# A change to a kernel

A Trainium2 kernel in raw Bass. Each change is traced through the code before it is run; then its result is given, and at the end why.

## The inputs

From the reference program:

~~~python
kernel_name = 'mk_cond_resid_d2_seqx_r2_a4591e'
_drawn_inputs = setup_inputs
def setup_inputs(seed: int=0):
    np.random.seed(seed)
    _w = jnp.asarray
    def _rec_inputs():
        import jax
        import jax.numpy as jnp
        _rk = jax.random.key(seed)
        x = -7.109e-05 + 0.9999 * jax.random.normal(jax.random.fold_in(_rk, 1), (8, 512, 2048), jnp.float32)
        _lenS = 512 - jax.random.randint(jax.random.fold_in(_rk, 7), (8,), 0, max(1, 512 // 4) + 1, jnp.int32)
        _lenS2 = 512 - jax.random.randint(jax.random.fold_in(_rk, 8), (8,), 0, max(1, 512 // 4) + 1, jnp.int32)
        itok_B_0_15 = jax.random.randint(jax.random.fold_in(_rk, 11), (8,), 0, 16, jnp.int32)
        itok_B_9_3973 = jax.random.randint(jax.random.fold_in(_rk, 12), (8,), 9, 1987, jnp.int32)
        return (x, itok_B_0_15, itok_B_9_3973)
    x, itok_B_0_15, itok_B_9_3973 = _rec_inputs()
    def _L0_cond_setup():
        import jax, jax.numpy as jnp
        import numpy as np
        MAX_LORAS = 16
        IN, OUT = (2048, 2048)
        B, S = (8, 1024)
        key = jax.random.key(seed)
        k1, k2, k3 = jax.random.split(key, 3)
        x = jax.random.normal(k1, (B, S, IN), dtype=jnp.float32)
        adapter_ids = jax.random.randint(k2, (B,), 0, MAX_LORAS)
        weight = jax.random.normal(k3, (MAX_LORAS, OUT, IN), dtype=jnp.float32) * 0.02
        return {'x': x, 'adapter_ids': adapter_ids, 'weight': weight}
    _L0_cond_all = _L0_cond_setup()
    _L0_cond_in = {k: v for k, v in _L0_cond_all.items() if k in ('weight',)}
    del _L0_cond_all
    def _L1_cond_setup():
        import jax, jax.numpy as jnp
        import numpy as np
        from jax import lax
        B, E, T = (32, 256, 2048)
        K = 5
        PAD = (K - 1) // 2
        key = jax.random.key(seed)
        k1, k2, k3 = jax.random.split(key, 3)
        x = jax.random.normal(k1, (B, E, T), dtype=jnp.float32)
        length = jax.random.randint(k2, (B,), 1, T + 1, dtype=jnp.int64)
        conv_w = jax.random.normal(k3, (1, 1, K), dtype=jnp.float32) * (1.0 / np.sqrt(K))
        return {'x': x, 'length': length, 'conv_w': conv_w}
    _L1_cond_all = _L1_cond_setup()
    _L1_cond_in = {k: v for k, v in _L1_cond_all.items() if k in ('conv_w',)}
    del _L1_cond_all
    return {'x': x, 'itok_B_0_15': itok_B_0_15, 'itok_B_9_3973': itok_B_9_3973, 'L0_cond_weight': _L0_cond_in['weight'], 'L1_cond_conv_w': _L1_cond_in['conv_w']}
def setup_inputs(seed=0):
    import zlib
    import numpy as np
    out = dict(_drawn_inputs(seed))
    spreads = {}
    factors = {'L1_cond_conv_w': 4.09}
    for name, (base, spread) in spreads.items():
        noise = np.random.default_rng([zlib.crc32(name.encode()), seed]).standard_normal(out[name].shape)
        drawn = base * np.exp(spread * noise) if base else spread * noise
        out[name] = jnp.asarray(drawn.astype(out[name].dtype))
    for name, factor in factors.items():
        out[name] = (out[name] * factor).astype(out[name].dtype)
    return out
~~~

## The kernel

This version passes the check below. Parts that the changes do not touch are left out, as marked.

~~~python
from contextlib import ExitStack
import concourse.bass as bass
from concourse import mybir
ALU = mybir.AluOpType
ACT = mybir.ActivationFunctionType
AX_X = mybir.AxisListType.X
F32 = mybir.dt.float32
F32R = mybir.dt.float32r
BF16 = mybir.dt.bfloat16
I32 = mybir.dt.int32
P = 128
BLK = 32
QUADS = P // BLK
ROWS = 512
HALF = 256
ORDER = [("C", 0, 0), ("C", 0, 1), ("C", 0, 2), ("C", 0, 3), ("P", 2, 0), ("P", 2, 1),
# ... lines 17 to 28 stand in the diff
X_HI = [("u", 0), ("u", 1), ("u", 2), ("u", 3), ("P", 2), ("P", 1), ("P", 4), ("P", 5), ("P", 6), ("P", 3), ("P", 7)]
X_LO_POOL = [("P", 2), ("P", 1), ("P", 4)]
X_LO_DVE = [("u", 0), ("u", 1), ("u", 2), ("u", 3), ("P", 5), ("P", 6), ("P", 3), ("P", 7)]
S_ORDER = [S1, S3, S2, S4]
S_NAMES = ["S1", "S3", "S2", "S4"]
def lora_gate_program(nc, x, adapter_ids, lengths, weight, conv_w, out):
    B, S, D = x.shape
    ADAPTERS, OUT_DIM, _ = weight.shape
    TAPS = conv_w.shape[-1]
    PAD = (TAPS - 1) // 2
    assert S == ROWS and OUT_DIM == D and D == 4 * ROWS
    CHUNKS = OUT_DIM // ROWS
    ST = S // P
    PAIRS = CHUNKS // 2
    N = B * PAIRS
    PAIR_COLS = 2 * ROWS
    ZS = 4
    RAWS = 6
    LOAD_INC = 16 * QUADS
# ... lines 48 to 83 stand in the diff
        return len(X_LO_POOL) * b + X_LO_POOL.index(what) + 1
    def x_los_dve(b, what):
        return len(X_LO_DVE) * b + X_LO_DVE.index(what) + 1
    def sums_made(b, name):
        return len(S_NAMES) * b + S_NAMES.index(name) + 1
    T_ORDER = [(1, 0), (1, 1), (2, 0), (2, 1), (3, 0), (3, 1), (4, 0), (4, 1)]
    def ts_made(n, r, v):
        return len(T_ORDER) * n + T_ORDER.index((r, v)) + 1
    def row_sums(b):
        return 12 * (b + 1)
    with ExitStack() as ctx:
        def sb(name, shape, dt=F32):
            return ctx.enter_context(nc.sbuf_tensor(name, shape, dt))
        def sem(name):
            return ctx.enter_context(nc.semaphore(name))
        with nc.sbuf_tensor("xs32", [P, 14, 4, HALF], F32) as xs32:
# ... lines 100 to 103 left out
        ring_hi = sb("ring_hi", [P, RING, 2 * ROWS], F32R)
        ring_lo = sb("ring_lo", [P, RING, 2 * ROWS], F32R)
        wblk = sb("wblk", [P, 4, 4, ROWS])
        wcl = sb("wcl", [P, 8, ROWS])
        raw = [sb(f"raw{i}", [P, ZS, HALF]) for i in range(RAWS)]
# ... lines 109 to 126 left out
        psum = ctx.enter_context(nc.psum_tensor("psum", [P, 4, 2, ROWS], F32))
# ... lines 128 to 131 left out
        raw_loaded = [sem(f"raw_loaded{i}") for i in range(RAWS)]
        turned = sem("turned")
        t_made = sem("t_made")
        s_made = sem("s_made")
        hi_ready = sem("hi_ready")
        lo_pool = sem("lo_pool")
# ... lines 138 to 141 left out
        unit_used = sem("unit_used")
        acc_read = sem("acc_read")
        residual_loaded = [[sem(f"residual_loaded{p}{h}") for h in range(2)] for p in range(PAIRS)]
# ... lines 145 to 152 left out
        stored = [[sem(f"stored{p}{h}") for h in range(2)] for p in range(PAIRS)]
# ... lines 154 to 159 left out
            return area32(u)
        def chunk_cols(n, c):
            m = PAIRS * (n % PAIRS) + c
            return slice(m * ROWS, (m + 1) * ROWS)
# ... lines 164 to 173 stand in the diff
            def load(name, source):
                s = PIECE[name]
# ... lines 176 to 183 stand in the diff
                load(("w", n, c, g, z), w_v[bass.ds(adapter, 1), PAIRS * (n % PAIRS) + c, z, g])
            def load_residual(b, p):
                if b == 0 and p == 1:
                    sp.wait_ge(setup_steps, SETUP_STEPS)
                for h in (1, 0):
                    if b > 0:
                        sp.wait_ge(stored[p][h], b * 16)
                    sp.dma_start(x1[:, 2 * h:2 * h + 2, p * PAIR_COLS:(p + 1) * PAIR_COLS],
                                 res_v[bass.ds(b, 1), p, h].rearrange("n p t j -> (n p) t j")
# ... lines 193 to 212 stand in the diff
                    load_residual(b, 0)
                if p == PAIRS - 1 and n + 1 < N:
                    for g in (1, 0):
                        for z in range(ZS):
                            load_x(b + 1, g, z)
                    adapter = adapter_of(b + 1)
# ... lines 219 to 228 left out
            for p in range(PAIRS):
                for h in range(2):
                    sp.wait_ge(stored[p][h], B * 16)
        @block.vector
        def _(dve):
# ... lines 234 to 238 left out
            def prepare_lengths():
# ... lines 240 to 257 left out
            def prepare_band():
                term = x1[:, 1, PAIR_COLS:PAIR_COLS + 3 * P].rearrange("p (n m) -> p n m", n=3)
                distance = x1[:, 0, PAIR_COLS:PAIR_COLS + 3 * P].rearrange("p (n m) -> p n m", n=3)
                dve.wait_ge(iota_ready, 2)
                chain(nc.vector.tensor_scalar(band[:, :, :], distance, 0.0, taps[:, 0:1],
                                              ALU.is_equal, ALU.mult))
                for j in range(1, TAPS):
                    chain(nc.vector.tensor_scalar(term, distance, float(j), taps[:, j:j + 1],
                                                  ALU.is_equal, ALU.mult))
                    chain(nc.vector.tensor_tensor(band[:, :, :], band[:, :, :], term, ALU.add))
            def turn(name, to):
# ... lines 269 to 297 stand in the diff
                if b > 0:
                    dve.wait_ge(unit_used, used(PAIRS * b - 1, ("P", 6, 1) if z >= ZS // 2 else ("P", 5, 1)))
                rows = slice(z % 2 * P, (z % 2 + 1) * P)
                at = A21 if z >= ZS // 2 else A11
                turn(("x", b, 0, z), xs32[:, at:at + 2].rearrange("p a j r -> p (a j) r")[:, :, rows])
            def lo_plain_x(b, u):
                dve.wait_ge(x_hi_ready, x_his(b, ("u", u)))
                ks = slice(2 * u, 2 * u + 2)
                nc.vector.tensor_tensor(xc_lo[:, ks, :].rearrange("p k r -> p (k r)"), x_staged(u),
                                        xc_hi[:, ks, :].rearrange("p k r -> p (k r)").bitcast(F32),
                                        ALU.subtract).then_inc(x_lo_dve, 1)
            def lo_x(b, r, source):
                hi, lo = AREA[r]
                dve.wait_ge(x_hi_ready, x_his(b, ("P", r)))
                nc.vector.tensor_tensor(area(lo), area32(source), area(hi).bitcast(F32),
                                        ALU.subtract).then_inc(x_lo_dve, 1)
            def lo_x5(b):
                dve.wait_ge(x_lo_pool, x_los_pool(b, ("P", 2)))
                dve.wait_ge(s_made, sums_made(b, "S4"))
                lo_x(b, 5, S1)
            def sum_x(b, name, a, c, op):
                to = S_ORDER[S_NAMES.index(name)]
                nc.vector.tensor_tensor(area32(to), area32(a), area32(c), op).then_inc(s_made, 1)
            def make_s1(b):
                if b > 0:
                    dve.wait_ge(unit_used, used(PAIRS * b - 1, ("P", 3, 1)))
                dve.wait_ge(turned, turns("x", b, 0, ZS - 1))
                sum_x(b, "S1", A21, A22, ALU.add)
            def make_s32(b):
                if b > 0:
                    dve.wait_ge(unit_used, used(PAIRS * b - 1, ("P", 7, 1)))
                sum_x(b, "S3", A11, A21, ALU.subtract)
                dve.wait_ge(s_made, sums_made(b, "S3"))
                sum_x(b, "S2", S1, A11, ALU.subtract)
            def make_s4(b):
                dve.wait_ge(s_made, sums_made(b, "S2"))
                sum_x(b, "S4", A12, S2, ALU.subtract)
# ... lines 335 to 341 stand in the diff
                nc.vector.tensor_tensor(wblk_half(to, v), wblk_half(a, v), wblk_half(c, v),
                                        ALU.subtract).then_inc(t_made, 1)
            def make_t1(n, v):
                dve.wait_ge(turned, turns("w", n, 1, 0, ZS - 1))
                dve.wait_ge(lo_dve, dve_los(n, ("P", 1, v)))
                make_t(n, 1, v)
            def make_t2(n, v):
                dve.wait_ge(lo_dve, dve_los(n, ("P", 5, v)))
                make_t(n, 2, v)
            def make_t3(n, v):
                dve.wait_ge(t_made, ts_made(n, 1, v))
                make_t(n, 3, v)
            def make_t4(n, v):
                dve.wait_ge(lo_pool, pool_los(n, ("P", 3, v)))
                dve.wait_ge(t_made, ts_made(n, 3, v))
                make_t(n, 4, v)
            def add(n, name, acc, h, c, after=None):
                p = n % PAIRS
                dve.wait_ge(residual_loaded[p][h], (n // PAIRS + 1) * 16)
                if after is not None:
                    dve.wait_ge(acc_read, reads(n, after))
                part_of = x1[:, 2 * h:2 * h + 2, chunk_cols(n, c)]
                nc.vector.tensor_tensor(part_of, psum[:, acc], part_of, ALU.add).then_inc(acc_read, 1)
            def add_cl21(n):
                dve.wait_ge(unit_used, used(n, ("C", 0, 3)))
# ... lines 367 to 391 stand in the diff
            def masked_sums(b, tiles, after):
                n = PAIRS * b + PAIRS - 1
                first = dve.value_load(start_i[0:1, b:b + 1], min_val=0, max_val=D - ROWS)
                dve.wait_ge(acc_read, reads(n, after))
                for t in tiles:
# ... lines 397 to 399 left out
                    nc.vector.scalar_tensor_tensor(
# ... lines 401 to 403 left out
                        accum_out=part[:, t, CHUNKS - 1:CHUNKS]).then_inc(masked_summed, 1)
            def row_means(b):
                dve.wait_ge(row_summed, row_sums(b))
                dve.wait_ge(masked_summed, ST * (b + 1))
# ... lines 408 to 411 left out
                nc.vector.tensor_reduce(mean[:, 1:ST + 1], weighed[:, :, :], AX_X, ALU.add).then_inc(mean_ready, 1)
            def finish_pair(n):
                add_b21(n)
                if n % PAIRS == PAIRS - 1:
# ... lines 416 to 462 stand in the diff
                add_e1(n)
                if p == 0:
                    lo_x(b, 6, S2)
                make_t3(n, 0)
                make_t3(n, 1)
                add_g11(n)
                if p == 0:
                    lo_x(b, 3, S4)
                    lo_x(b, 7, S3)
                if ahead:
                    for z in range(ZS):
                        turn_plain_x(b + 1, z)
# ... lines 475 to 482 stand in the diff
                make_t4(n, 0)
                make_t4(n, 1)
                if ahead:
                    lo_plain_x(b + 1, 0)
                    lo_plain_x(b + 1, 1)
                    make_s1(b + 1)
                if n + 1 < N:
                    turn_blocks(n + 1, 0)
                add_s3(n)
                if n + 1 < N:
# ... lines 493 to 500 stand in the diff
                    lo_plain_x(b + 1, 2)
            finish_pair(N - 1)
            assert step[0] == SETUP_STEPS
        @block.scalar
        def _(act):
            def load_head(name, source):
                s = PIECE[name]
# ... lines 508 to 520 stand in the diff
                elif u[1] == 3:
# ... lines 522 to 532 stand in the diff
                nc.scalar.copy(area(AREA[r][0]), area32(source)).then_inc(x_hi_ready, 1)
            def round_x2(b):
                act.wait_ge(x_lo_dve, x_los_dve(b, ("u", 0)))
                act.wait_ge(turned, turns("x", b, 0, ZS - 1))
                round_x(2, A12)
            def round_x1(b):
                act.wait_ge(x_lo_dve, x_los_dve(b, ("u", 2)))
                round_x(1, A11)
            def round_x4(b):
                if b > 0:
                    act.wait_ge(unit_used, used(PAIRS * b - 1, ("P", 4, 1)))
                round_x(4, A22)
            def round_x5(b):
                act.wait_ge(s_made, sums_made(b, "S2"))
                act.wait_ge(x_lo_pool, x_los_pool(b, ("P", 1)))
                round_x(5, S1)
            def round_x6(b):
                act.wait_ge(x_lo_pool, x_los_pool(b, ("P", 4)))
                act.wait_ge(s_made, sums_made(b, "S2"))
                round_x(6, S2)
            def round_x3(b):
                act.wait_ge(s_made, sums_made(b, "S4"))
                act.wait_ge(x_lo_dve, x_los_dve(b, ("P", 5)))
                round_x(3, S4)
            def round_x7(b):
                act.wait_ge(s_made, sums_made(b, "S3"))
                round_x(7, S3)
            summed = [0]
            def row_sum(n, c, h, after):
                m = PAIRS * (n % PAIRS) + c
                if m == CHUNKS - 1:
                    return
                act.wait_ge(acc_read, reads(n, after))
                for t in range(2 * h, 2 * h + 2):
                    if summed[0] > 0:
                        act.wait_ge(row_summed, summed[0])
                    nc.scalar.activation(junk[:, 1, :], x1[:, t, chunk_cols(n, c)], ACT.Copy,
                                         accum_out=part[:, t, m:m + 1]).then_inc(row_summed, 1)
                    summed[0] += 1
            def open_gate(b):
                act.wait_ge(conv_ready, b + 1)
                nc.scalar.activation(gate[:, :], psum[:, EPS, 0, 0:ST], ACT.Sigmoid).then_inc(gate_read, 1)
                act.wait_ge(gate_read, b + 1)
                nc.scalar.add(gate1[:, :], gate[:, :], 1.0).then_inc(gate_ready, 1)
# ... lines 577 to 580 left out
                nc.scalar.mul(x1[:, t, cols], x1[:, t, cols], gate1[:, t:t + 1]).then_inc(scaled, 1)
                scalings[0] += 1
            def store(b, p, h):
# ... lines 584 to 621 stand in the diff
                if p == 0:
                    round_x1(b)
                if closing:
# ... lines 625 to 634 left out
                if closing:
                    scale(0, 1)
                    store(b - 1, 0, 0)
                if closing:
# ... lines 639 to 646 stand in the diff
                    scale(1, 2)
                round_w(n, ("C", 1, 0))
                if closing:
# ... lines 650 to 686 left out
        def _(pool):
            distance = x1[:, 0, PAIR_COLS:PAIR_COLS + 3 * P].rearrange("p (n m) -> p n m", n=3)
            for n, shift in enumerate((0, -P, P)):
                last = nc.gpsimd.iota(distance[:, n, :], pattern=[[-1, P]], base=shift + PAD,
                                      channel_multiplier=1, allow_small_or_imprecise_dtypes=True)
            last.then_inc(iota_ready, 1)
            nc.gpsimd.iota(column[:, :], pattern=[[1, ROWS]], base=0, channel_multiplier=0,
                           allow_small_or_imprecise_dtypes=True).then_inc(iota_ready, 1)
            def lo_w(n, u):
                g = unit(n, u)
# ... lines 697 to 703 stand in the diff
                hi, lo = AREA[r]
                pool.wait_ge(x_hi_ready, x_his(b, ("P", r)))
                nc.gpsimd.tensor_tensor(area(lo), area32(source), area(hi).bitcast(F32),
                                        ALU.subtract).then_inc(x_lo_pool, 1)
            for n in range(N):
# ... lines 709 to 714 stand in the diff
                lo_w(n, ("P", 2, 0))
                if p == 0:
                    pool.wait_ge(x_lo_dve, x_los_dve(b, ("u", 3)))
                    lo_x(b, 1, A11)
# ... lines 719 to 734 left out
        def _(pe):
            def wait_lo(n, u):
                if u in ON_DVE:
# ... lines 738 to 748 stand in the diff
                        nc.tensor.matmul(acc, xc_hi[:, 2 * w + k, rows], hi, start=first(t) and k == 0, stop=False,
                                         skip_group_check=True)
                        nc.tensor.matmul(acc, xc_lo[:, 2 * w + k, rows], hi, start=False, stop=False,
# ... lines 752 to 758 stand in the diff
                                              start=False, stop=last and k == 1, skip_group_check=True)
                return mm
            def chunk_unit(n, c, w):
                u = ("C", c, w)
                pe.wait_ge(hi_ready, unit(n, u) + 1)
                if n % PAIRS == 0 and c == 0:
                    pe.wait_ge(x_lo_dve, x_los_dve(n // PAIRS, ("u", w)))
                return u
            def product(n, r, acc, first):
                b = n // PAIRS
                hi, lo = AREA[r]
                for v in range(2):
                    u = ("P", r, v)
                    g = unit(n, u)
                    pe.wait_ge(hi_ready, g + 1)
# ... lines 774 to 793 left out
                    mm.then_inc(unit_used, 1)
            def convolve(b):
                acc = psum[:, EPS, 0, 0:ST]
                pe.wait_ge(mean_ready, b + 1)
                pe.wait_ge(acc_read, reads(PAIRS * b + PAIRS - 1, "e12"))
# ... lines 799 to 816 stand in the diff
                product(n, 5, EPS, True)
                u = chunk_unit(n, 1, 0)
                pe.wait_ge(acc_read, reads(n, "cl21"))
                plain(n, u, (2, 3), lambda t: True, False)
                pe.wait_ge(acc_read, reads(n, "e1"))
                plain(n, u, (0, 1), lambda t: False, False).then_inc(unit_used, 1)
                pe.wait_ge(acc_read, reads(n, "s1"))
                product(n, 6, BETA, False)
                u = chunk_unit(n, 1, 1)
                plain(n, u, (2, 3, 0, 1), lambda t: False, False).then_inc(unit_used, 1)
                product(n, 3, EPS, False)
                pe.wait_ge(acc_read, reads(n, "s2"))
                product(n, 7, BETA, False)
                for w in (2, 3):
                    u = chunk_unit(n, 1, w)
                    plain(n, u, (2, 3, 0, 1), lambda t: False, w == 3).then_inc(unit_used, 1)
                pe.wait_ge(acc_read, reads(n, "s3"))
# ... lines 834 to 853 left out
~~~

## The check

Each version is built for the chip and then run in the instruction-level simulator with its race detector on. The run must end, and the outputs must be finite and agree with the reference within bounds. A version can fail by a data race, a semaphore race, a deadlock, NaN or inf, wrong values, a read of memory that it has not written, or a refusal by the build. The simulator fills memory that was never written with NaN and refuses most reads of bytes that still belong to an earlier tile.

## Change 1, to the kernel above

~~~diff
--- before.py
+++ after.py
@@ -17,12 +17,15 @@
          ("P", 1, 0), ("P", 1, 1), ("P", 5, 0), ("P", 5, 1), ("C", 1, 0), ("P", 6, 0), ("P", 6, 1),
          ("C", 1, 1), ("P", 3, 0), ("P", 3, 1), ("P", 7, 0), ("P", 7, 1), ("C", 1, 2), ("C", 1, 3),
          ("P", 4, 0), ("P", 4, 1)]
+ORDER_FIRST = [("C", c, u) for c in range(2) for u in range(4)] + [("P", r, v) for r in (2, 1, 5, 6, 3, 7, 4) for v in range(2)]
 UNITS = len(ORDER)
 UNIT = {u: i for i, u in enumerate(ORDER)}
+UNIT_FIRST = {u: i for i, u in enumerate(ORDER_FIRST)}
 RING = 3
 ON_DVE = [("P", 1, 0), ("P", 1, 1), ("P", 5, 0), ("P", 5, 1)]
 BETA, CL, GAMMA, EPS = range(4)
 READS = ["cl21", "s1", "e1", "g11", "s2", "s3", "e12", "cl22", "b21"]
+READS_FIRST = ["cl22", "cl21", "g11", "s1", "e1", "e12a", "s2", "e12", "s3", "b21"]
 AREA = {2: (0, 1), 1: (2, 3), 5: (4, 5), 6: (7, 6), 3: (8, 9), 7: (10, 11), 4: (12, 13)}
 A11, A12, A21, A22 = 4, 5, 6, 7
 S1, S2, S3, S4 = 8, 6, 11, 9
@@ -48,36 +51,43 @@
     SETUP_STEPS = 12 + 2 * (CHUNKS - 1) + 1 + 2 * (TAPS - 1)
     x_v = x.rearrange("n (z c b) (q g i) -> n z g q b c i", z=ZS, b=BLK, q=QUADS, g=2)
     w_v = weight.rearrange("a (m z c b) (q g i) -> a m z g q b c i", m=CHUNKS, z=ZS, b=BLK, q=QUADS, g=2)
+    x_first = x.rearrange("n (c b) (q g i) -> n g q b c i", b=BLK, q=QUADS, g=2)
+    w_first = weight.rearrange("a (m c b) (q g i) -> a m g q b c i", m=CHUNKS, b=BLK, q=QUADS, g=2)
     res_v = x.rearrange("n (h t p) (r j) -> n r h p t j", h=2, p=P, r=PAIRS)
     out_v = out.rearrange("n (h t p) (r j) -> n r h p t j", h=2, p=P, r=PAIRS)
-    pieces = []
-    for z in range(ZS):
-        pieces += [("x", 0, 1, z), ("w", 0, 0, 1, z)]
+    pieces = [("x first", 0), ("w first", 0), ("x first", 1), ("w first", 1),
+              ("x next", 0), ("x next", 1), ("w next", 0), ("w next", 1)]
+    pieces += [("w", 0, 1, 1, z) for z in range(ZS)]
     pieces += [("x", 0, 0, z) for z in range(ZS)] + [("w", 0, 0, 0, z) for z in range(ZS)]
+    pieces += [("w", 0, 1, 0, z) for z in range(ZS)]
     for n in range(N):
-        pieces += [("w", n, 1, 0, z) for z in range(ZS)]
-        pieces += [("w", n, 1, 1, z) for z in range(ZS)]
+        if n > 0:
+            pieces += [("w", n, 1, 0, z) for z in range(ZS)]
+            pieces += [("w", n, 1, 1, z) for z in range(ZS)]
         if n + 1 < N:
             if n % PAIRS == PAIRS - 1:
                 pieces += [("x", n // PAIRS + 1, 1, z) for z in range(ZS)]
                 pieces += [("x", n // PAIRS + 1, 0, z) for z in range(ZS)]
             pieces += [("w", n + 1, 0, 0, z) for z in range(ZS)]
             pieces += [("w", n + 1, 0, 1, z) for z in range(ZS)]
-    HEAD = 14
+    HEAD = 12
     PIECE = {name: s for s, name in enumerate(pieces)}
     def turns(*name):
         return PIECE[name] + 1
     def unit(n, u):
-        return UNITS * n + UNIT[u]
+        return UNITS * n + UNIT[u] if n > 0 else UNIT_FIRST[u]
     def used(n, u):
         return unit(n, u) + 1
     def dve_los(n, u):
         return len(ON_DVE) * n + ON_DVE.index(u) + 1
     def pool_los(n, u):
-        before = sum(v not in ON_DVE for v in ORDER[:UNIT[u] + 1])
+        order = ORDER if n > 0 else ORDER_FIRST
+        before = sum(v not in ON_DVE for v in order[:order.index(u) + 1])
         return (UNITS - len(ON_DVE)) * n + before
     def reads(n, name):
-        return len(READS) * n + READS.index(name) + 1
+        if n == 0:
+            return READS_FIRST.index(name) + 1
+        return len(READS_FIRST) + len(READS) * (n - 1) + READS.index(name) + 1
     def x_his(b, what):
         return len(X_HI) * b + X_HI.index(what) + 1
     def x_los_pool(b, what):
@@ -164,10 +174,23 @@
         def wblk_half(slot, v):
             return wblk[:, slot, 2 * v:2 * v + 2, :].rearrange("p j o -> p (j o)")
         SLOT_OF = {2: 1, 1: 0, 5: 0, 6: 0, 3: 3, 7: 2, 4: 3}
-        def unit_source(u):
+        def unit_source(n, u):
+            if n == 0 and u[:2] == ("C", 1):
+                return wblk_half(2 + u[2] // 2, u[2] % 2)
             if u[0] == "C":
                 return wcl[:, 2 * u[2]:2 * u[2] + 2, :].rearrange("p k o -> p (k o)")
             return wblk_half(SLOT_OF[u[1]], u[2])
+        def raw_part(s, q, source):
+            runs = source.shape[-1]
+            return raw[s % RAWS][BLK * q:BLK * (q + 1)].rearrange("p c i -> p (c i)").rearrange("p (c i) -> p c i", i=runs)
+        def first_x(u):
+            return x_first[bass.ds(0, 1), 1][:, :, :, :, u * 2 * BLK:(u + 1) * 2 * BLK]
+        def first_w(u, adapter):
+            return w_first[bass.ds(adapter, 1), 0, 1][:, :, :, :, u * 2 * BLK:(u + 1) * 2 * BLK]
+        def next_x(h):
+            return x_first[bass.ds(0, 1), 1][:, :, :, 8 * h:8 * (h + 1), 4 * BLK:8 * BLK]
+        def next_w(h, adapter):
+            return w_first[bass.ds(adapter, 1), 0, 1][:, :, :, 8 * h:8 * (h + 1), 4 * BLK:8 * BLK]
         @block.sync
         def _(sp):
             sp.dma_start(ids[:, :], adapter_ids.rearrange("(a n) -> a n", a=1)).then_inc(ids_loaded, 16)
@@ -176,8 +199,8 @@
                 if s >= RAWS:
                     sp.wait_ge(turned, s - RAWS + 1)
                 for q in range(QUADS // 2 if s < HEAD else QUADS):
-                    sp.dma_start(raw[s % RAWS][BLK * q:BLK * (q + 1)],
-                                 source[:, q].rearrange("n b c i -> (n b) c i")).then_inc(raw_loaded[s % RAWS], 16)
+                    sp.dma_start(raw_part(s, q, source), source[:, q].rearrange("n b c i -> (n b) c i")
+                                 ).then_inc(raw_loaded[s % RAWS], 16)
             def load_x(b, g, z):
                 load(("x", b, g, z), x_v[bass.ds(b, 1), z, g])
             def load_w(n, c, g, z, adapter):
@@ -193,20 +216,25 @@
                                  ).then_inc(residual_loaded[p][h], 16)
             def adapter_of(b):
                 return sp.value_load(ids[0:1, b:b + 1], min_val=0, max_val=ADAPTERS - 1)
-            load_x(0, 1, 0)
+            load(("x first", 0), first_x(0))
             sp.wait_ge(ids_loaded, 16)
             adapter = adapter_of(0)
-            load_w(0, 0, 1, 0, adapter)
-            for z in range(1, ZS):
-                load_x(0, 1, z)
-                load_w(0, 0, 1, z, adapter)
+            load(("w first", 0), first_w(0, adapter))
+            load(("x first", 1), first_x(1))
+            load(("w first", 1), first_w(1, adapter))
+            for h in range(2):
+                load(("x next", h), next_x(h))
+            for h in range(2):
+                load(("w next", h), next_w(h, adapter))
+            for z in range(ZS):
+                load_w(0, 1, 1, z, adapter)
             for z in range(ZS):
                 load_x(0, 0, z)
             for z in range(ZS):
                 load_w(0, 0, 0, z, adapter)
             for n in range(N):
                 b, p = n // PAIRS, n % PAIRS
-                for g in range(2):
+                for g in range(2 if n > 0 else 1):
                     for z in range(ZS):
                         load_w(n, 1, g, z, adapter)
                 if p == 0:
@@ -269,29 +297,27 @@
                 s = PIECE[name]
                 dve.wait_ge(raw_loaded[s % RAWS], LOAD_INC * (s // RAWS + 1))
                 nc.vector.transpose(to.rearrange("p t (c b) -> p t c b", b=BLK),
-                                    raw[s % RAWS][:, :, :].rearrange("p c (t i) -> p t c i", i=BLK)
+                                    raw[s % RAWS][:, :, :].rearrange("p c i -> p (c i)").rearrange(
+                                        "p (c t i) -> p t c i", t=to.shape[1], i=BLK)
                                     ).then_inc(turned, 1)
             def turn_blocks(n, c):
-                if n > 0 or c == 1:
-                    if c == 0:
-                        dve.wait_ge(lo_pool, pool_los(n - 1, ("P", 6, 1)))
-                    elif n > 0:
-                        dve.wait_ge(lo_pool, pool_los(n - 1, ("P", 4, 1)))
-                    if n > 0:
-                        dve.wait_ge(t_made, ts_made(n - 1, 4, 1))
+                if n > 0:
+                    dve.wait_ge(lo_pool, pool_los(n - 1, ("P", 4, 1) if c == 1 else ("P", 6, 1)))
+                    dve.wait_ge(t_made, ts_made(n - 1, 4, 1))
+                elif c == 1:
+                    dve.wait_ge(lo_pool, pool_los(0, ("C", 1, 3)))
                 for z in range(ZS):
                     turn(("w", n, c, 0, z),
                          wblk[:, 2 * c:2 * c + 2].rearrange("p s j o -> p (s j) o")[:, :, z * P:(z + 1) * P])
             def turn_plain(n, c):
                 if c == 1:
                     dve.wait_ge(lo_pool, pool_los(n, ("C", 0, 3)))
-                elif n > 0:
-                    dve.wait_ge(lo_pool, pool_los(n - 1, ("C", 1, 3)))
+                else:
+                    dve.wait_ge(lo_pool, pool_los(n - 1, ("C", 1 if n > 1 else 0, 3)))
                 for z in range(ZS):
                     turn(("w", n, c, 1, z), wcl[:, :, z * P:(z + 1) * P])
             def turn_plain_x(b, z):
-                if b > 0:
-                    dve.wait_ge(unit_used, used(PAIRS * b - 1, ("P", 1, 1)))
+                dve.wait_ge(unit_used, used(PAIRS * b - 1, ("P", 1, 1)))
                 turn(("x", b, 1, z), xs32[:, 0:4].rearrange("p a j r -> p (a j r)").rearrange(
                     "p (k r) -> p k r", r=ROWS)[:, :, z * P:(z + 1) * P])
             def turn_block_x(b, z):
@@ -335,7 +361,7 @@
             def lo_w(n, u):
                 g = unit(n, u)
                 dve.wait_ge(hi_ready, g + 1)
-                nc.vector.tensor_tensor(ring_lo[:, g % RING, :], unit_source(u),
+                nc.vector.tensor_tensor(ring_lo[:, g % RING, :], unit_source(n, u),
                                         ring_hi[:, g % RING, :].bitcast(F32), ALU.subtract).then_inc(lo_dve, 1)
             def make_t(n, r, v):
                 to, a, c = {1: (0, 2, 0), 2: (0, 3, 0), 3: (2, 3, 2), 4: (3, 1, 0)}[r]
@@ -367,25 +393,28 @@
                 add(n, "cl21", CL, 1, 0)
             def add_g11(n):
                 dve.wait_ge(unit_used, used(n, ("P", 2, 1)))
-                add(n, "g11", GAMMA, 0, 0, "s1")
+                add(n, "g11", GAMMA, 0, 0, "s1" if n > 0 else None)
             def add_s1(n):
                 dve.wait_ge(unit_used, used(n, ("P", 1, 1)))
-                add(n, "s1", BETA, 0, 0)
+                add(n, "s1", BETA, 0, 0, "g11" if n == 0 else None)
             def add_e1(n):
                 dve.wait_ge(unit_used, used(n, ("P", 5, 1)))
-                add(n, "e1", EPS, 1, 1)
+                add(n, "e1", EPS if n > 0 else GAMMA, 1, 1, "cl22" if n == 0 else None)
+            def add_e12a():
+                dve.wait_ge(unit_used, used(0, ("P", 5, 1)))
+                add(0, "e12a", GAMMA, 0, 1)
             def add_s2(n):
                 dve.wait_ge(unit_used, used(n, ("P", 6, 1)))
-                add(n, "s2", BETA, 0, 1)
+                add(n, "s2", BETA, 0, 1, "e12a" if n == 0 else None)
             def add_s3(n):
                 dve.wait_ge(unit_used, used(n, ("P", 7, 1)))
                 add(n, "s3", BETA, 1, 1, "e1")
             def add_e12(n):
-                dve.wait_ge(unit_used, used(n, ("C", 1, 3)))
+                dve.wait_ge(unit_used, used(n, ("C", 1, 3) if n > 0 else ("P", 3, 1)))
                 add(n, "e12", EPS, 0, 1, "s2")
             def add_cl22(n):
                 dve.wait_ge(unit_used, used(n, ("C", 1, 3)))
-                add(n, "cl22", CL, 1, 1, "s3")
+                add(n, "cl22", CL if n > 0 else BETA, 1, 1, "s3" if n > 0 else None)
             def add_b21(n):
                 dve.wait_ge(unit_used, used(n, ("P", 4, 1)))
                 add(n, "b21", BETA, 1, 0, "cl21")
@@ -416,47 +445,75 @@
                     b = n // PAIRS
                     masked_sums(b, range(2, ST), "b21")
                     row_means(b)
-            for z in range(ZS):
-                turn_plain_x(0, z)
-                turn(("w", 0, 0, 1, z), wcl[:, :, z * P:(z + 1) * P])
-            turn_block_x(0, 0)
-            turn_block_x(0, 1)
-            lo_plain_x(0, 0)
-            turn_block_x(0, 2)
-            turn_block_x(0, 3)
-            lo_plain_x(0, 1)
-            turn_blocks(0, 0)
+            staged = xs32[:, 0:4].rearrange("p a j r -> p (a j r)").rearrange("p (k r) -> p k r", r=ROWS)
+            for u in range(2):
+                turn(("x first", u), staged[:, 2 * u:2 * u + 2, :])
+                turn(("w first", u), wcl[:, 2 * u:2 * u + 2, :])
+                lo_plain_x(0, u)
+            for h in range(2):
+                turn(("x next", h), staged[:, 4:8, h * HALF:(h + 1) * HALF])
+            for h in range(2):
+                turn(("w next", h), wcl[:, 4:8, h * HALF:(h + 1) * HALF])
             lo_plain_x(0, 2)
             lo_plain_x(0, 3)
+            for z in range(ZS):
+                turn(("w", 0, 1, 1, z),
+                     wblk[:, 2:4].rearrange("p s j o -> p (s j) o")[:, :, z * P:(z + 1) * P])
+            for z in range(ZS):
+                turn_block_x(0, z)
             make_s1(0)
-            for n in range(N):
+            make_s32(0)
+            make_s4(0)
+            turn_blocks(0, 0)
+            turn_blocks(0, 1)
+            prepare_lengths()
+            prepare_band()
+            lo_x5(0)
+            lo_x(0, 6, S2)
+            lo_x(0, 3, S4)
+            lo_x(0, 7, S3)
+            lo_w(0, ("P", 1, 0))
+            make_t1(0, 0)
+            add_cl22(0)
+            add_cl21(0)
+            lo_w(0, ("P", 1, 1))
+            make_t1(0, 1)
+            lo_w(0, ("P", 5, 0))
+            make_t2(0, 0)
+            add_g11(0)
+            lo_w(0, ("P", 5, 1))
+            make_t2(0, 1)
+            add_s1(0)
+            make_t3(0, 0)
+            make_t3(0, 1)
+            add_e1(0)
+            add_e12a()
+            add_s2(0)
+            turn_blocks(1, 0)
+            make_t4(0, 0)
+            make_t4(0, 1)
+            add_e12(0)
+            turn_plain(1, 0)
+            add_s3(0)
+            for n in range(1, N):
                 b, p = n // PAIRS, n % PAIRS
                 ahead = p == PAIRS - 1 and n + 1 < N
-                if n > 0:
-                    finish_pair(n - 1)
+                finish_pair(n - 1)
                 turn_blocks(n, 1)
                 if p == 0:
-                    if b > 0:
-                        lo_plain_x(b, 3)
+                    lo_plain_x(b, 3)
                     make_s32(b)
-                if n > 0:
-                    if p == 0:
-                        make_s4(b)
-                    turn_plain(n, 1)
-                    if p == 0:
-                        lo_x5(b)
+                    make_s4(b)
+                turn_plain(n, 1)
+                if p == 0:
+                    lo_x5(b)
                 lo_w(n, ("P", 1, 0))
                 make_t1(n, 0)
                 lo_w(n, ("P", 1, 1))
                 make_t1(n, 1)
-                if n == 0:
-                    make_s4(b)
                 lo_w(n, ("P", 5, 0))
                 make_t2(n, 0)
                 lo_w(n, ("P", 5, 1))
-                if n == 0:
-                    lo_x5(b)
-                    turn_plain(n, 1)
                 add_cl21(n)
                 add_s1(n)
                 make_t2(n, 1)
@@ -475,8 +532,6 @@
                     for z in range(ZS // 2):
                         turn_block_x(b + 1, z)
                 add_s2(n)
-                if n == 0:
-                    prepare_lengths()
                 if ahead:
                     for z in range(ZS // 2, ZS):
                         turn_block_x(b + 1, z)
@@ -493,8 +548,6 @@
                     turn_plain(n + 1, 0)
                 add_e12(n)
                 add_cl22(n)
-                if n == 0:
-                    prepare_band()
                 if p == PAIRS - 1:
                     masked_sums(b, range(2), "e12")
                 if ahead:
@@ -508,13 +561,17 @@
                 if s >= RAWS:
                     act.wait_ge(turned, s - RAWS + 1)
                 for q in range(QUADS // 2, QUADS):
-                    act.dma_start(raw[s % RAWS][BLK * q:BLK * (q + 1)],
-                                  source[:, q].rearrange("n b c i -> (n b) c i")).then_inc(raw_loaded[s % RAWS], 16)
+                    act.dma_start(raw_part(s, q, source), source[:, q].rearrange("n b c i -> (n b) c i")
+                                  ).then_inc(raw_loaded[s % RAWS], 16)
+            def load_head_w(z):
+                load_head(("w", 0, 1, 1, z), w_v[bass.ds(adapter, 1), 1, z, 1])
             def round_w(n, u):
                 g = unit(n, u)
                 if g >= RING:
                     act.wait_ge(unit_used, g - RING + 1)
-                if u[0] == "C":
+                if n == 0 and u[:2] == ("C", 0):
+                    act.wait_ge(turned, turns("w first", u[2]) if u[2] < 2 else turns("w next", 1))
+                elif u[0] == "C":
                     act.wait_ge(turned, turns("w", n, u[1], 1, ZS - 1))
                 elif u[1] in (1, 2):
                     act.wait_ge(turned, turns("w", n, 0, 0, ZS - 1))
@@ -522,11 +579,13 @@
                     act.wait_ge(turned, turns("w", n, 1, 0, ZS - 1))
                 else:
                     act.wait_ge(t_made, ts_made(n, {5: 1, 6: 2, 7: 3, 4: 4}[u[1]], u[2]))
-                nc.scalar.copy(ring_hi[:, g % RING, :], unit_source(u)).then_inc(hi_ready, 1)
+                nc.scalar.copy(ring_hi[:, g % RING, :], unit_source(n, u)).then_inc(hi_ready, 1)
             def round_plain_x(b, u):
                 if b > 0:
                     act.wait_ge(unit_used, used(PAIRS * b - 1, ("C", 1, u)))
-                act.wait_ge(turned, turns("x", b, 1, ZS - 1))
+                    act.wait_ge(turned, turns("x", b, 1, ZS - 1))
+                else:
+                    act.wait_ge(turned, turns("x first", u) if u < 2 else turns("x next", 1))
                 nc.scalar.copy(xc_hi[:, 2 * u:2 * u + 2, :].rearrange("p k r -> p (k r)"), x_staged(u)
                                ).then_inc(x_hi_ready, 1)
             def round_x(r, source):
@@ -584,38 +643,60 @@
                 act.wait_ge(scaled, scalings[0])
                 act.dma_start(out_v[bass.ds(b, 1), p, h].rearrange("n p t j -> (n p) t j"),
                               x1[:, 2 * h:2 * h + 2, p * PAIR_COLS:(p + 1) * PAIR_COLS]).then_inc(stored[p][h], 16)
-            load_head(("x", 0, 1, 0), x_v[bass.ds(0, 1), 0, 1])
+            load_head(("x first", 0), first_x(0))
             act.wait_ge(ids_loaded, 16)
             adapter = act.value_load(ids[0:1, 0:1], min_val=0, max_val=ADAPTERS - 1)
-            load_head(("w", 0, 0, 1, 0), w_v[bass.ds(adapter, 1), 0, 0, 1])
-            for z in range(1, ZS):
-                load_head(("x", 0, 1, z), x_v[bass.ds(0, 1), z, 1])
-                load_head(("w", 0, 0, 1, z), w_v[bass.ds(adapter, 1), 0, z, 1])
-            for z in range(ZS):
-                load_head(("x", 0, 0, z), x_v[bass.ds(0, 1), z, 0])
-            for z in range(HEAD - 3 * ZS):
-                load_head(("w", 0, 0, 0, z), w_v[bass.ds(adapter, 1), 0, z, 0])
+            load_head(("w first", 0), first_w(0, adapter))
+            load_head(("x first", 1), first_x(1))
+            load_head(("w first", 1), first_w(1, adapter))
+            for h in range(2):
+                load_head(("x next", h), next_x(h))
+            round_plain_x(0, 0)
+            load_head(("w next", 0), next_w(0, adapter))
+            round_w(0, ("C", 0, 0))
+            load_head(("w next", 1), next_w(1, adapter))
+            round_plain_x(0, 1)
+            load_head_w(0)
+            round_w(0, ("C", 0, 1))
+            load_head_w(1)
+            load_head_w(2)
+            load_head_w(3)
+            round_plain_x(0, 2)
+            round_plain_x(0, 3)
+            round_w(0, ("C", 0, 2))
             act.dma_start(len_i[:, :], lengths.rearrange("(a n) -> a n", a=1).to_broadcast([P, B])
                           ).then_inc(consts_loaded, 16)
             act.dma_start(taps[:, :], conv_w.rearrange("a b k -> (a b) k").to_broadcast([P, TAPS])
                           ).then_inc(consts_loaded, 16)
+            round_w(0, ("C", 0, 3))
             for u in range(4):
-                round_plain_x(0, u)
-                if u < RING:
-                    round_w(0, ("C", 0, u))
-            for n in range(N):
+                round_w(0, ("C", 1, u))
+            round_x2(0)
+            round_x1(0)
+            round_x4(0)
+            round_w(0, ("P", 2, 0))
+            round_x5(0)
+            round_x6(0)
+            round_w(0, ("P", 2, 1))
+            round_x3(0)
+            round_x7(0)
+            for r in (1, 5, 6, 3, 7, 4):
+                if r == 3:
+                    row_sum(0, 0, 0, "s1")
+                for v in range(2):
+                    round_w(0, ("P", r, v))
+            for n in range(1, N):
                 b, p = n // PAIRS, n % PAIRS
                 ahead = p == PAIRS - 1 and n + 1 < N
-                closing = p == 0 and b > 0
-                if n > 0:
-                    round_w(n, ("C", 0, 0))
-                    if closing:
-                        round_plain_x(b, 3)
-                    round_w(n, ("C", 0, 1))
-                    round_w(n, ("C", 0, 2))
-                    row_sum(n - 1, 1, 0, "e12")
-                    row_sum(n - 1, 1, 1, "cl22")
-                    row_sum(n - 1, 0, 1, "b21")
+                closing = p == 0
+                round_w(n, ("C", 0, 0))
+                if closing:
+                    round_plain_x(b, 3)
+                round_w(n, ("C", 0, 1))
+                round_w(n, ("C", 0, 2))
+                row_sum(n - 1, 1, 0, "e12")
+                row_sum(n - 1, 1, 1, "cl22" if n > 1 else "s3")
+                row_sum(n - 1, 0, 1, "b21")
                 if p == 0:
                     round_x2(b)
                 round_w(n, ("C", 0, 3))
@@ -639,8 +720,6 @@
                     round_x5(b)
                 round_w(n, ("P", 1, 0))
                 round_w(n, ("P", 1, 1))
-                if n == 0:
-                    round_x5(b)
                 round_w(n, ("P", 5, 0))
                 round_w(n, ("P", 5, 1))
                 if closing:
@@ -697,7 +776,7 @@
                 pool.wait_ge(hi_ready, g + 1)
                 for k in range(2):
                     half = slice(k * ROWS, (k + 1) * ROWS)
-                    last = nc.gpsimd.tensor_tensor(ring_lo[:, g % RING, half], unit_source(u)[:, half],
+                    last = nc.gpsimd.tensor_tensor(ring_lo[:, g % RING, half], unit_source(n, u)[:, half],
                                                    ring_hi[:, g % RING, half].bitcast(F32), ALU.subtract)
                 last.then_inc(lo_pool, 1)
             def lo_x(b, r, source):
@@ -709,6 +788,15 @@
                 b, p = n // PAIRS, n % PAIRS
                 for u in range(4):
                     lo_w(n, ("C", 0, u))
+                if n == 0:
+                    for u in range(4):
+                        lo_w(n, ("C", 1, u))
+                    for r, source in ((2, A12), (1, A11), (4, A22)):
+                        lo_x(b, r, source)
+                    for r in (2, 6, 3, 7, 4):
+                        for v in range(2):
+                            lo_w(n, ("P", r, v))
+                    continue
                 if p == 0:
                     pool.wait_ge(x_lo_dve, x_los_dve(b, ("u", 1)))
                     lo_x(b, 2, A12)
@@ -738,11 +826,15 @@
                     pe.wait_ge(lo_dve, dve_los(n, u))
                 else:
                     pe.wait_ge(lo_pool, pool_los(n, u))
+            def plain_at(n, c, t):
+                if t < 2:
+                    return EPS if c else GAMMA
+                return BETA if n == 0 and c else CL
             def plain(n, u, tiles, first, last):
                 _, c, w = u
                 g = unit(n, u)
                 for t in tiles:
-                    acc = psum[:, (EPS if c else GAMMA) if t < 2 else CL, t % 2, :]
+                    acc = psum[:, plain_at(n, c, t), t % 2, :]
                     rows = slice(t * P, (t + 1) * P)
                     for k in range(2):
                         hi = ring_hi[:, g % RING, k * ROWS:(k + 1) * ROWS]
@@ -752,7 +844,7 @@
                                          skip_group_check=True)
                 wait_lo(n, u)
                 for t in tiles:
-                    acc = psum[:, (EPS if c else GAMMA) if t < 2 else CL, t % 2, :]
+                    acc = psum[:, plain_at(n, c, t), t % 2, :]
                     rows = slice(t * P, (t + 1) * P)
                     for k in range(2):
                         mm = nc.tensor.matmul(acc, xc_hi[:, 2 * w + k, rows], ring_lo[:, g % RING, k * ROWS:(k + 1) * ROWS],
@@ -799,18 +891,33 @@
                 nc.tensor.matmul(acc, band[:, 0, :], mean[:, 1:ST + 1], start=True, stop=False)
                 nc.tensor.matmul(acc, band[:, 1, :], mean[:, 0:ST], start=False, stop=False)
                 nc.tensor.matmul(acc, band[:, 2, :], mean[:, 2:ST + 2], start=False, stop=True).then_inc(conv_ready, 1)
-            for n in range(N):
+            for c in range(2):
+                for w in range(4):
+                    u = chunk_unit(0, c, w)
+                    plain(0, u, range(ST), lambda t: w == 0, w == 3 and c == 0).then_inc(unit_used, 1)
+            product(0, 2, GAMMA, False)
+            pe.wait_ge(acc_read, reads(0, "cl22"))
+            product(0, 1, BETA, True)
+            pe.wait_ge(acc_read, reads(0, "g11"))
+            product(0, 5, GAMMA, True)
+            pe.wait_ge(acc_read, reads(0, "s1"))
+            product(0, 6, BETA, False)
+            product(0, 3, EPS, False)
+            pe.wait_ge(acc_read, reads(0, "s2"))
+            product(0, 7, BETA, False)
+            pe.wait_ge(acc_read, reads(0, "s3"))
+            product(0, 4, BETA, False)
+            for n in range(1, N):
                 b, p = n // PAIRS, n % PAIRS
                 for w in range(4):
                     u = chunk_unit(n, 0, w)
-                    if w == 0 and n > 0:
-                        pe.wait_ge(acc_read, reads(n - 1, "cl22"))
+                    if w == 0:
+                        pe.wait_ge(acc_read, reads(n - 1, "cl22" if n > 1 else "e12"))
                     plain(n, u, range(ST), lambda t: w == 0, w == 3).then_inc(unit_used, 1)
                     if w == 1 and p == 0 and b > 0:
                         convolve(b - 1)
                 product(n, 2, GAMMA, False)
-                if n > 0:
-                    pe.wait_ge(acc_read, reads(n - 1, "b21"))
+                pe.wait_ge(acc_read, reads(n - 1, "b21"))
                 product(n, 1, BETA, True)
                 if p == 0 and b > 0:
                     pe.wait_ge(gate_read, b)
~~~

### Trace

1. Hunks in order.
- ORDER_FIRST, UNIT_FIRST and READS_FIRST give pair 0 its own unit and read order.
- `pieces`, HEAD 14 to 12: new "first"/"next" pieces; `raw` slots are s % 6.
- `unit`, `pool_los`, `reads` branch on n == 0.
- `unit_source(n, u)`: C1 of pair 0 is read from wblk slots 2 and 3.
- sync: new load order. DVE: `turn` reshapes raw; waits change; the pair-0 sequence is unrolled.
- scalar: unrolled head and rounding. Pool: unrolled pair 0. PE: `plain_at`, unrolled pair 0.

2. Counts. ORDER_FIRST holds 8 + 14 = 22 units, equal to UNITS (6+6+2+2+2+2+2 = 22 from ORDER). So `UNITS * n` stays right for n=1. READS_FIRST has 10 names; DVE adds in pair 0: cl22, cl21, g11, s1, e1, e12a, s2, e12, s3, then b21 from finish_pair(0). That is the listed order. T order: t1(0), t1(1), t2(0), t2(1), t3, t3, t4, t4 matches T_ORDER. ON_DVE order P1,0 P1,1 P5,0 P5,1 matches.

3. Piece order against turns. Pieces: 0 x first0, 1 w first0, 2 x first1, 3 w first1, 4-5 x next, 6-7 w next, 8-11 w(0,1,1), 12-15 x(0,0), 16-19 w(0,0,0), 20-23 w(0,1,0), then n=0's w(1,0,0) 24-27 and w(1,0,1) 28-31 (PAIRS = 2). DVE turns: first0 x, w; first1 x, w; x next; w next; w(0,1,1); block x; turn_blocks(0,0); turn_blocks(0,1); turn_blocks(1,0); turn_plain(1,0). Same order. Sync loads match: `range(2 if n > 0 else 1)` loads (0,1,0) after (0,0,0). Scalar halves: s = 0..11, through load_head_w(3) = piece 11; HEAD 12. Equal.

4. Shapes of raw_part. x_first is n g q b c i with c = 512/32 = 16 and i = 2048/(4·2) = 256. first_x takes i of 64: 16·64 = 1024 = ZS·HALF = 4·256. next_x: 8 c by 128 = 1024. w_first drops m with an integer index after `bass.ds(adapter,1), 0, 1`, leaving n q b c i. The five-axis slice then fits. `source[:, q]` gives n b c i. Good.
turn: `(c t i)` with t = to.shape[1]: first: t = 2, c = 16, to is [P,2,512]. next: to [P,4,256], c = 8, t = 4, i = 32. Regular: t = 8, c = 4: column c·256 + t·32 + i, as before. The feature index is q·512 + g·256 + t·32 + i; u covers t = 2u, 2u+1; next covers t = 4..7. Consistent with k = t in g=1.

5. Does the ring on scalar deadlock? round_w(C,0,3) is unit 3, waiting unit_used >= 1: PE's plain(0, C00) needs x_lo_dve for u0 and lo_pool. x_lo order in X_LO_DVE: u0,u1,u2,u3,P5,P6,P3,P7. DVE issues u0,u1,u2,u3, lo_x5, 6, 3, 7. Matches. x_hi order: u0..u3, P2,1,4,5,6,3,7; scalar gives 2,1,4,5,6,3,7. Matches.

6. Scalar interleaving. load_head for piece s ≥ 6 waits `turned, s-5`. "w next" 0 is s=6: turned ≥ 1. s=7: turned ≥ 2. load_head_w(0) s=8: 3, which is x first1. DVE before it: lo_plain_x(0,0) waits x_hi 1, issued by round_plain_x(0,0) earlier. load_head_w(1) s=9: turned ≥ 4. s=10: 5; DVE passes lo_plain_x(0,1), which needs round_plain_x(0,1), earlier. s=11: 6. Closes. round_plain_x(0,2) needs turned 6; round_w(C,0,2) needs turned 8, and DVE turns 7, 8 wait only on loads. DVE lo_plain_x(0,2),(0,3) then wait x_hi 3, 4. No cycle.

7. Block x: A11 = slot 4,5, where raw areas AREA[5] hi=4. turn_block_x with b=0 has no wait; slots 4..7 are first written here. AREA: P2 (0,1), P1 (2,3) overwrite staged x in slots 0..3. How are staged readers kept ahead? round_x2 waits `x_los_dve(b,("u",0))` = 1 and `turned` of the last block x. Each area is [P,4,256] = 1024 floats, so one slot holds k = 2 rows: u0 = slot 0, u1 = slot 1, u2 = slot 2, u3 = slot 3. P2 hi writes slot 0 after u0's reads. Pool lo_x(0,2) writes slot 1: the old code waited `x_los_dve(b, ("u",1))`; the pair-0 code has no such wait. Is it ordered otherwise? Pool waits x_hi ≥ P2, set by round_x2, which waits turned(x,0,0,3) = 16. DVE turn 16 is issued after lo_plain_x(0,3). Pool lo_w(C,0,*) and C1 do not wait on x_lo_dve. lo_w(C10) waits hi_ready 5, whose round waits unit_used 2 (g=4), i.e. PE's C01, which waited x_lo ≥ 2. pool's C,1,3 is g=7: unit_used 5 → C00..C03 all used → x_lo_dve ≥ 4. So all staged x is read before Pool's lo_x. Transitively ordered. Pool lo_x(0,1) writes slot 3 likewise.

8. round_x1 slot 2 waits u2. Area 4 is (12,13), S1 = 8, S3 = 11, S2 = 6, S4 = 9; P5 (4,5), P6 (7,6), P3 (8,9), P7 (10,11). round_x5 writes slot 4 = A11: readers make_s32's S3 and S2 (waits S2 sums), Pool lo P1 and round_x1: waits pool ("P",1); good. It does not wait on slot 4's readers elsewhere. lo_x5 writes 5 = A12: readers round_x2, lo P2, S4: waits both. round_x6 writes 7 = A22: readers S1, round_x4, lo P4: waits P4. lo_x(0,6) writes slot 6 (S2) in place from S2; S4 read S2: lo_x5 waited S4. S2 overwrites A21, read by S1 and S3: `sum_x S2` waits S3. round_x3 writes 8 over S1 after S4 and P5 lo; good. lo_x3 writes 9 from S4 in place. round_x7 writes 10; lo_x7 writes 11 in place. make_s1 waits turned, make_s4 S2. Pool before P7 needs nothing.

9. Does DVE stall? lo_x5(0) needs x_hi P5; scalar round_x5 needs Pool P1, Pool needs C units done: PE C00..C02 and on. Scalar reaches round_x5 after round_w(P,2,0): unit 8, unit_used ≥ 6, turned w(0,0,0) = 20. DVE turn_blocks(0,0) has no wait; turn_blocks(0,1) waits pool_los(0, C13) = 8. Needs PE to use C00..C04: plain waits x_lo, lo_pool; fine. It overwrites wblk slots 2,3 that hold C1; round by scalar of C13 precedes Pool's lo through hi_ready. Good. prepare_lengths and prepare_band run before residuals? load_residual(0,1) waits setup_steps; sync issues it after load w(0,1,0) and load_residual(0,0). DVE x1 scratch use precedes. band's scratch is PAIR_COLS on; residual pair 1 waits. Pair 0 residual writes x1 columns 0..1023 only. consts DMA is issued on scalar before the C03 round; no wait on DVE beyond earlier. Fine. SETUP_STEPS is unchanged in total.

10. wcl hazards: turn_plain(0,1) is no longer made; turn_plain(1,0) waits pool_los(0,("C",0,3)) since n > 1 is false: wcl read last by C03. turn "w next" writes k 4..7, "w first" 0..3. Right.
T: T1 writes slot 0 (2−0); W blocks: make_t1 waits turned w(0,1,0,3)=24 and dve_los P1. P1 uses slot 0, P2 slot 1; T2 = 3 − 0 into slot 0 after P5's DVE lo. T3 = slot 3 − slot 2 into slot 2; waits T1; T4: 1 − 0 into slot 3: waits Pool P3 lo, and slot 3 is also read by T2, T3. P3's source is slot 3, P7's slot 2, P6 slot 0. make_t → T4 reads slots 1, 0: name {4:(3,1,0)}. turn_blocks(1,0) writes slots 0 and 1, and is now issued BEFORE make_t4(0,*).

11. The wait inside turn_blocks(1,0): `if n > 0:` `lo_pool, pool_los(0, ("P",6,1))` then `dve.wait_ge(t_made, ts_made(n - 1, 4, 1))` with ts_made(0,4,1) = 8. DVE waits for t_made ≥ 8 before issuing make_t4(0,0) and make_t4(0,1), which are the seventh and eighth increments. Could anything else raise t_made? Its only printed increments are in make_t, on this same DVE queue; T1, T2, T3 give 6. The DVE stream is in order, so the wait at 8 sees 6 and stays. Is the order really turn_blocks(1,0) then make_t4? The diff prints `add_s2(0)`, `turn_blocks(1, 0)`, `make_t4(0, 0)`, `make_t4(0, 1)`. In the loop for n ≥ 1 the order is make_t4 first, then turn_blocks(n + 1, 0). Could N be 1? B = 8, PAIRS = 2, so N = 16 and the piece exists. The stop is certain, if DVE gets there.

12. Does DVE get there without an earlier fault? PSUM: CL and others: C0 tiles 0,1 in GAMMA, 2,3 in CL; C1 tiles 0,1 EPS, 2,3 BETA. product(0,2,GAMMA). BETA restarts for P1 after cl22 read: cl22 reads both halves. GAMMA restarts at P5 after g11 read. e1 and e12a read GAMMA after P5; s1 BETA after P1; s2 after P6. PE waits: product 6 needs s1; DVE add_s1 follows g11. All reachable. add_cl22 is before lo_w(P,1,1): needs unit_used of C13, done. Scalar row_sum(0,0,0,"s1") is before P3 rounds: s1 precedes; fine. add_s2 needs P6 used, which needs P6 rounds from T2 and Pool. All reached.

13. Forecast: no earlier race stands out; the riskiest shared bytes, staged x slots, close in step 7. The DVE waits at t_made ≥ 8 with only 6 ever made before it, on every schedule. PE, scalar, Pool and sync then starve: P4 rounds wait T4. The expected end is a hang.

Verdict before the run: it deadlocks (chance of passing: 3 in 100).

### Result

The version deadlocked.

~~~text
DeadlockException: Deadlock detected!
simulate(): machine quiescent with 18 timeline(s) still parked — deadlock:
  core 0 I-10121: parked on SemWait { wait: SyncWait { sync_type: semaphore, id: 113, ant_name: Some("hi_ready"), wait_mode: sem_ge_imm, wait_value: Some(21), wait_reg: None }, receive_overhead_ns: 35 }
  core 0 I-11386: parked on SemWait { wait: SyncWait { sync_type: semaphore, id: 120, ant_name: Some("acc_read"), wait_mode: sem_ge_imm, wait_value: Some(9), wait_reg: None }, receive_overhead_ns: 12 }
  core 0 I-17806: parked on SemWait { wait: SyncWait { sync_type: semaphore, id: 110, ant_name: Some("turned"), wait_mode: sem_ge_imm, wait_value: Some(25), wait_reg: None }, receive_overhead_ns: 0 }
[cut]
~~~

## Trying a fix

Step 11 found this. The message's hi_ready 21 is P4's first unit, acc_read 9 is pair 0's s3, and turned 25 is turn_blocks(1, 0)'s first piece. Both make_t4(0, v) calls must precede turn_blocks(1, 0), whose wait protects slots 0 and 1. The message is cut.

~~~diff
--- before.py
+++ after.py
@@ -490,7 +490,7 @@
             add_e12a()
             add_s2(0)
-            turn_blocks(1, 0)
             make_t4(0, 0)
             make_t4(0, 1)
+            turn_blocks(1, 0)
             add_e12(0)
             turn_plain(1, 0)
~~~

The seventh and eighth t_made increments are now issued before the wait for 8. make_t4 waits only on Pool's P3 units and T3, which need no piece of pair 1. The order of turns stays 24 to 27, then 28 to 31, as loaded, and slots 0 and 1 stay protected. The risk is a race or wrong value in pair 0 or at its hand-over to pair 1, which the deadlock hid, or in left-out lines. Chance of passing: 82 in 100.

The patched version passed the check.

The run confirms that this order lets Vector go on, and that no hidden race or wrong value fails the check; it shows nothing of a chip, where the patched version was not run. The patch cures the fault. It gives up no possible overlap, because `make_t4` reads slots 0 and 1, which `turn_blocks(1, 0)` overwrites. The unrolled first pair stays otherwise as it was, and the printed code shows no other place to mend.

## Why change 1 failed

A wait on an in-order engine cannot be met by increments issued behind it on the same engine. That VectorE's queue is strict FIFO is from the Trainium skill's PSUM page; that `make_t` is the printed source of t_made is from the code. Before the change, the loop issued `make_t4` ahead of `turn_blocks(n + 1, 0)`. A chip would hang too (not run): the skill's page on hangs lists unsatisfiable semaphore waits as a cause.

The trace in hindsight. The forecast of the change was right, and by the true cause. Step 11 decided it: a wait for 8 with six increments possible ahead of it.

One false detail: step 9 says "Needs PE to use C00..C04". No unit C04 exists; pool_los 8 takes the rounding of unit 7, which waits for unit_used 5, that is C00 to C03 and ("C", 1, 0). The conclusion stands. Step 7's "A11 = slot 4,5" is loose as well: A11 is slot 4 and A12 slot 5, as step 8 has them; nothing rests on it.

Step 9's "no wait on DVE beyond earlier" rests on the left-out body of `prepare_lengths`. The failing run settles that doubt: acc_read is awaited at `s3`, beyond the wait for `s2`, so the Vector stream got past both preparations. The patched version's pass also bears out step 13's view that no earlier race stands out.

To carry over. When instructions on an in-order engine are moved, as when a loop's first trip is unrolled by hand, check each wait against the increments issued ahead of it on the same in-order engine. Here a helper's wait on t_made had been moved ahead of the calls that make its last two counts.
